# Expert-phase gather: ordering of the token-row loads into the four-slot staging ring, with expert tiles skipped at run time

A Trainium2 kernel in raw Bass for eight cores, reviewed for correctness before it was run.

## The reference

~~~python
import numpy as np
import jax
import jax.numpy as jnp
def _softmax(x, axis=-1):
    return jax.nn.softmax(x, axis=axis)
def _gelu(x):
    return jax.nn.gelu(x, approximate=True)
def _silu(x):
    return jax.nn.silu(x)
def _sigmoid(x):
    return jax.nn.sigmoid(x)
def _layernorm(x, axis=-1, eps=1e-5):
    m = jnp.mean(x, axis=axis, keepdims=True)
    v = jnp.var(x, axis=axis, keepdims=True)
    return (x - m) / jnp.sqrt(v + eps)
def _scatter_add(tgt, idx, src, axis=0):
    return tgt.at[idx].add(src)
def _segment_sum(src, seg, n):
    return jax.ops.segment_sum(src, seg, n)
kernel_name = 'mk_prb_d1_jaxref_1024_a22f3e'
def setup_inputs(seed: int = 0):
    np.random.seed(seed)
    _w = jnp.asarray
    def _L0_attn_setup():
        import jax, jax.numpy as jnp
        import numpy as np
        B, N, H = (4, 4096, 1024)
        NUM_HEADS = 16
        HEAD_DIM = H // NUM_HEADS
        EPS = 1e-05
        def _layernorm(x, g, b):
            mu = jnp.mean(x, axis=-1, keepdims=True)
            var = jnp.mean(jnp.square(x - mu), axis=-1, keepdims=True)
            return (x - mu) * jax.lax.rsqrt(var + EPS) * g + b
        key = jax.random.key(seed)
        ks = jax.random.split(key, 12)
        s = 0.02
        return {'x': jax.random.normal(ks[0], (B, N, H), dtype=jnp.float32), 'w_qkv': jax.random.normal(ks[1], (3 * H, H), dtype=jnp.float32) * s, 'b_qkv': jax.random.normal(ks[2], (3 * H,), dtype=jnp.float32) * s, 'w_g1': jax.random.normal(ks[3], (HEAD_DIM, H), dtype=jnp.float32) * s, 'b_g1': jax.random.normal(ks[4], (HEAD_DIM,), dtype=jnp.float32) * s, 'w_g2': jax.random.normal(ks[5], (H, HEAD_DIM), dtype=jnp.float32) * s, 'b_g2': jax.random.normal(ks[6], (H,), dtype=jnp.float32) * s, 'w_out': jax.random.normal(ks[7], (H, H), dtype=jnp.float32) * s, 'b_out': jax.random.normal(ks[8], (H,), dtype=jnp.float32) * s, 'ln_g': jnp.ones((H,), dtype=jnp.float32), 'ln_b': jnp.zeros((H,), dtype=jnp.float32)}
    _L0_attn_in = _L0_attn_setup()
    def _L0_ffn_setup():
        import jax, jax.numpy as jnp
        import numpy as np
        B, T, D, E, TOP_K = (4, 4096, 1024, 8, 2)
        CAPACITY_FACTOR = 1.5
        key = jax.random.key(seed)
        k1, k2, k3 = jax.random.split(key, 3)
        x = jax.random.normal(k1, (B, T, D), dtype=jnp.float32)
        Wr = jax.random.normal(k2, (E, D), dtype=jnp.float32) * 0.02
        We = jax.random.normal(k3, (E, D, D), dtype=jnp.float32) * 0.02
        return {'x': x, 'Wr': Wr, 'We': We}
    _L0_ffn_in = _L0_ffn_setup()
    _d = {
        "L0_attn_x": _L0_attn_in["x"],
        "L0_attn_w_qkv": _L0_attn_in["w_qkv"],
        "L0_attn_b_qkv": _L0_attn_in["b_qkv"],
        "L0_attn_w_g1": _L0_attn_in["w_g1"],
        "L0_attn_b_g1": _L0_attn_in["b_g1"],
        "L0_attn_w_g2": _L0_attn_in["w_g2"],
        "L0_attn_b_g2": _L0_attn_in["b_g2"],
        "L0_attn_w_out": _L0_attn_in["w_out"],
        "L0_attn_b_out": _L0_attn_in["b_out"],
        "L0_attn_ln_g": _L0_attn_in["ln_g"],
        "L0_attn_ln_b": _L0_attn_in["ln_b"],
        "L0_ffn_Wr": _L0_ffn_in["Wr"],
        "L0_ffn_We": _L0_ffn_in["We"],
    }
    _x0 = _d["L0_attn_x"]
    _d["L0_attn_x"] = jax.random.normal(jax.random.fold_in(jax.random.key(seed), 1), (8, 2048, 1024), dtype=_x0.dtype)
    del _x0
    return _d
def reference(L0_attn_x, L0_attn_w_qkv, L0_attn_b_qkv, L0_attn_w_g1, L0_attn_b_g1, L0_attn_w_g2, L0_attn_b_g2, L0_attn_w_out, L0_attn_b_out, L0_attn_ln_g, L0_attn_ln_b, L0_ffn_Wr, L0_ffn_We):
    def _L0_attn_ref(x, w_qkv, b_qkv, w_g1, b_g1, w_g2, b_g2, w_out, b_out, ln_g, ln_b):
        import jax, jax.numpy as jnp
        import numpy as np
        B, N, H = (4, 4096, 1024)
        NUM_HEADS = 16
        HEAD_DIM = H // NUM_HEADS
        EPS = 1e-05
        def _layernorm(x, g, b):
            mu = jnp.mean(x, axis=-1, keepdims=True)
            var = jnp.mean(jnp.square(x - mu), axis=-1, keepdims=True)
            return (x - mu) * jax.lax.rsqrt(var + EPS) * g + b
        b, n, hdim = x.shape
        qkv = jnp.einsum('bnh,oh->bno', x, w_qkv) + b_qkv
        q, k, v = jnp.split(qkv, 3, axis=-1)
        def split_heads(t):
            return t.reshape(b, n, NUM_HEADS, HEAD_DIM).transpose(0, 2, 1, 3)
        q, k, v = (split_heads(q), split_heads(k), split_heads(v))
        q = jax.nn.silu(q)
        k = jax.nn.softmax(k, axis=-2)
        if n <= HEAD_DIM:
            attn = jnp.einsum('bhnd,bhmd->bhnm', q, k)
            out = jnp.einsum('bhnm,bhmd->bhnd', attn, v)
        else:
            kv = jnp.einsum('bhnd,bhne->bhde', k, v)
            out = jnp.einsum('bhnd,bhde->bhne', q, kv)
        out = out.transpose(0, 2, 1, 3).reshape(b, n, hdim)
        out = _layernorm(out, ln_g, ln_b)
        gate_hidden = jnp.einsum('bnh,dh->bnd', x, w_g1) + b_g1
        gate = jax.nn.sigmoid(jnp.einsum('bnd,hd->bnh', gate_hidden, w_g2) + b_g2)
        out = out * gate
        out = jnp.einsum('bnh,oh->bno', out, w_out) + b_out
        return out
    def _L0_ffn_ref(x, Wr, We):
        import jax, jax.numpy as jnp
        import numpy as np
        B, T, D, E, TOP_K = (4, 4096, 1024, 8, 2)
        CAPACITY_FACTOR = 1.5
        Bb, Tt, Dd = x.shape
        Ee = Wr.shape[0]
        K = TOP_K
        C = int(Tt * K / Ee * CAPACITY_FACTOR) + 1
        logits = jnp.einsum('btd,ed->bte', x, Wr)
        top_vals, top_idx = jax.lax.top_k(logits, K)
        w = jax.nn.softmax(top_vals, axis=-1)
        flat_e = top_idx.reshape(Bb, Tt * K)
        oh = jax.nn.one_hot(flat_e, Ee, dtype=jnp.int32)
        pos_all = jnp.cumsum(oh, axis=1) - oh
        pos = jnp.take_along_axis(pos_all, flat_e[..., None], axis=-1)[..., 0]
        keep = pos < C
        b_idx = jnp.arange(Bb, dtype=jnp.int32)[:, None]
        dst = (b_idx * Ee + flat_e) * C + pos
        dst = jnp.where(keep, dst, Bb * Ee * C).reshape(-1)
        x_rep = jnp.repeat(x, K, axis=1).reshape(-1, Dd)
        buf = jnp.zeros((Bb * Ee * C, Dd), dtype=x.dtype).at[dst].add(x_rep, mode='drop')
        expert_in = buf.reshape(Bb, Ee, C, Dd)
        expert_out = jnp.einsum('becd,edf->becf', expert_in, We)
        gathered = jnp.take(expert_out.reshape(Bb * Ee * C, Dd), dst, axis=0, mode='fill', fill_value=0.0)
        gathered = gathered.reshape(Bb, Tt, K, Dd)
        out = jnp.einsum('btk,btkd->btd', w, gathered)
        return out
    x = L0_attn_x
    xn = _layernorm(x, axis=-1)
    x = x + _L0_attn_ref(xn, L0_attn_w_qkv, L0_attn_b_qkv, L0_attn_w_g1, L0_attn_b_g1, L0_attn_w_g2, L0_attn_b_g2, L0_attn_w_out, L0_attn_b_out, L0_attn_ln_g, L0_attn_ln_b) + _L0_ffn_ref(xn, L0_ffn_Wr, L0_ffn_We)
    return x
~~~

## The kernel before

This version failed with a data race:

~~~text
RaceCondition: Single-core race (core 0)
WRITE(stage) without proper synchronization with prior op WRITE(stage) that updates c_xg0 to 32, but this WRITE only waited on c_xg0 >= 16. Both are SDMA packets (numbered per (queue, engine) ring, over the whole run, in the order their producers registered them): prior is packets on SWDGE queue 0 (qPoolDynamic) engines 0,1,2,3,4,5,6,7,8,9,10,11,12,13,14,15 (#50 on engine 0); current is packets on SWDGE queue 0 (qPoolDynamic) engines 0,1,2,3,4,5,6,7,8,9,10,11,12,13,14,15 (#54 on engine 0): same ring (engine 0), but no packet from #50 up to (not including) #54 carries DMB or WB, and a bit on th [cut]
Prior Instruction I-7515 :  PL DMACopy out=[dt.bfloat16@stage_set:[[16384, 128], [1, 1024]]] in=[dt.bfloat16@xn_d_set:[[1024, 2048], [1, 1024]], dt.uint32@tabs_set+4:[[56, 128], [1, 1]], R[Pool_last_index]] queue=qPoolDynamic mode=Copy oob_is_err=True cce_op=AluOpType.bypass single_packet=False ant_dge_precooked=False  update:S[c_xg0]+=16
Current Instruction I-7527 :  PL DMACopy out=[dt.bfloat16@stage_set:[[16384, 128], [1, 1024]]] in=[dt.bfloat16@xn_d_set:[[1024, 2048], [1, 1024]], dt.uint32@tabs_set+8:[[56, 128], [1, 1]], R[Pool_last_index]] queue=qPoolDynamic mode=Copy oob_is_err=True cce_op=AluOpType.bypass single_packet=False ant_dge_precooked=False  update:S[c_xg0]+=16
~~~

~~~python
import contextlib
import numpy as np
import concourse.bass as bass
import concourse.mybir as mybir
from concourse.bass_utils import run_bass_kernel_spmd
F32 = mybir.dt.float32
BF16 = mybir.dt.bfloat16
U32 = mybir.dt.uint32
I32 = mybir.dt.int32
AF = mybir.ActivationFunctionType
ALU = mybir.AluOpType
AX = mybir.AxisListType
T = 2048
D = 1024
HC = 8
NT = 16
NB = 4
E = 8
CAP = 769
ET = 7
SE = ET * 128
NSLOT = E * SE
NJE = E * ET
EPS = 1e-5
class Count:
    def __init__(self, sem):
        self.sem = sem
        self.n = 0
    def up(self, k):
        self.n += k
        return (self, self.n)
class Lane:
    def __init__(self, sem):
        self.count = Count(sem)
        self.steps = []
        self.passed = {}
    def after(self, *toks):
        for tok in toks:
            if tok is None:
                continue
            c, v = tok
            if self.passed.get(c, 0) < v:
                self.passed[c] = v
                self.steps.append((None, c, v))
    def run(self, make, *toks, sig=True):
        self.after(*toks)
        if not sig:
            self.steps.append((make, None, 0))
            return None
        self.steps.append((make, self.count, 1))
        return self.count.up(1)
    def move(self, slot, out, in_, *toks):
        self.after(*toks)
        self.steps.append((lambda eng: eng.dma_start(out=out, in_=in_), slot, 16))
        return slot.up(16)
    @contextlib.contextmanager
    def when(self, key, floor):
        outer, known, at = self.steps, dict(self.passed), {}
        self.steps = []
        yield
        for make, c, v in self.steps:
            if make is not None and c is not None:
                at[c] = at.get(c, 0) + v
        skip = [(c, c.n - k, k) for c, k in at.items()]
        outer.append((("when", key, floor, self.steps, skip), None, 0))
        self.steps = outer
        self.passed = known
    def play(self, eng, steps=None, vals=None):
        for make, c, v in (self.steps if steps is None else steps):
            if make is None:
                eng.wait_ge(c.sem, v)
            elif isinstance(make, tuple) and make[0] == "read":
                vals = [eng.value_load(make[1][0:1, k:k + 1]) for k in range(E)]
            elif isinstance(make, tuple):
                _, key, floor, body, skip = make
                with eng.If(vals[key] > floor):
                    self.play(eng, body, vals)
                with eng.Else():
                    for d, base, k in skip:
                        if base > 0:
                            eng.wait_ge(d.sem, base)
                        eng.sem_inc(d.sem, k)
            elif c is None:
                make(eng)
            else:
                make(eng).then_inc(c.sem, v)
def build_nc():
    nc = bass.Bass("TRN2", target_bir_lowering=False)
    def din(n, s):
        return nc.dram_tensor(n, s, F32, kind="ExternalInput").ap()
    x_tm = din("x_tm", [T, D])
    wq_t = din("wq_t", [D, D])
    wk_t = din("wk_t", [D, D])
    wv_t = din("wv_t", [D, D])
    wo_t = din("wo_t", [D, D])
    wg1_t = din("wg1_t", [D, 64])
    wg2_t = din("wg2_t", [64, D])
    wr_t = din("wr_t", [D, E])
    we = din("we", [E, D, D])
    bq_d = din("bq_d", [128, HC])
    bk_d = din("bk_d", [128, HC])
    bg1_d = din("bg1_d", [64, 1])
    bg2_d = din("bg2_d", [128, HC])
    bv_d = din("bv_d", [128, D])
    bo_d = din("bo_d", [128, D])
    gam_d = din("gam", [128, HC])
    bet_d = din("bet", [128, HC])
    ltri_d = din("ltri", [128, 128])
    ident_d = din("ident", [128, 128])
    y = nc.dram_tensor("y", [T, D], F32, kind="ExternalOutput").ap()
    xn_d = nc.dram_tensor("xn_d", [T, D], BF16, kind="Internal").ap()
    tab_d = nc.dram_tensor("tab_d", [NSLOT + 128, 1], U32, kind="Internal").ap()
    eo_d = nc.dram_tensor("eo_d", [NSLOT + 128, D], BF16, kind="Internal").ap()
    with contextlib.ExitStack() as ctx:
        def sb(n, s, d):
            return ctx.enter_context(nc.sbuf_tensor(n, s, d))
        def counter(n):
            return Count(ctx.enter_context(nc.semaphore(n)))
        xnt = sb("xnt", [128, NT * D], BF16)
        vq = sb("vq", [128, NT * D], BF16)
        stage = sb("stage", [128, NT * D], BF16)
        wring = [sb(f"wr{i}", [128, HC * D], BF16) for i in range(3)]
        wlate = sb("wlate", [128, 2 * HC * D], BF16)
        wsl = [w[:] for w in wring] + [wlate[:, 0:HC * D], wlate[:, HC * D:2 * HC * D]]
        wv3 = [w.rearrange("p (c o) -> p c o", c=HC) for w in wsl]
        xnT = xnt[:].rearrange("p (c t) -> p c t", c=HC)
        zT = xnT
        v_sb = vq[:].rearrange("p (n d) -> p n d", n=NT)
        qT = vq[:].rearrange("p (c t) -> p c t", c=HC)
        def cut(region, at, n, d=BF16):
            k = 2 if d == F32 else 1
            a = region[:, at // 2: at // 2 + n * k]
            return a.bitcast(d) if d != BF16 else a
        KB = 1024
        xf = [cut(wlate, (16 + i * 4) * KB, D, F32) for i in range(4)]
        xhi = [cut(stage, i * 2 * KB, D) for i in range(4)]
        lo = [cut(stage, (8 + i * 2) * KB, D) for i in range(2)]
        xloT = [cut(stage, (12 + i * 2) * KB, D).rearrange("p (c k) -> p c k", c=HC)
                for i in range(2)]
        xnf = [cut(stage, (16 + i * 4) * KB, D, F32) for i in range(2)]
        xg = [cut(stage, i * 2 * KB, D) for i in range(4)]
        xgT = [cut(stage, (8 + i * 2) * KB, D).rearrange("p (c k) -> p c k", c=HC)
               for i in range(3)]
        eo = [cut(stage, (14 + i * 2) * KB, D) for i in range(3)]
        n_sb = [cut(stage, (20 + i * 2) * KB, D) for i in range(4)]
        gate = [cut(stage, (28 + i) * KB, 512) for i in range(2)]
        t1 = [cut(stage, (30 + i) * KB, 512) for i in range(2)]
        xb = [cut(vq, i * 4 * KB, D, F32) for i in range(5)]
        g0 = [cut(vq, (20 + i * 2) * KB, D) for i in range(2)]
        g1 = [cut(vq, (24 + i * 2) * KB, D) for i in range(2)]
        bo_sb = cut(vq, 28 * KB, D, F32)
        bv_sb = sb("bv_sb", [128, D], F32)
        gh = sb("gh", [64, T], BF16)
        wg1_sb = sb("wg1_sb", [128, HC, 64], BF16)
        wg2_sb = sb("wg2_sb", [64, D], BF16)
        wr_f = sb("wr_f", [128, HC, E], F32)
        wr_hl = sb("wr_hl", [128, HC, 2 * E], BF16)
        ident = sb("ident_sb", [128, 128], BF16)
        ltri = sb("ltri_sb", [128, 128], BF16)
        ones = sb("ones", [128, 128], BF16)
        bq_sb = sb("bq_sb", [128, HC], F32)
        bk_sb = sb("bk_sb", [128, HC], F32)
        bg1_sb = sb("bg1_sb", [64, 1], F32)
        bg2_sb = sb("bg2_sb", [128, HC], F32)
        gam_sb = sb("gam_sb", [128, HC], F32)
        bet_sb = sb("bet_sb", [128, HC], F32)
        eps_sb = sb("eps_sb", [128, 1], F32)
        half_sb = sb("half_sb", [128, 1], F32)
        bst = sb("bst", [128, 2, 2, 6], F32)
        mv = sb("mv", [128, 2, 2], F32)
        sd = sb("sd", [128, 2], F32)
        rs = sb("rs", [128, 2], F32)
        nmr = sb("nmr", [128, 2], F32)
        eT = [sb(f"eT{i}", [128, 512], BF16) for i in range(3)]
        e_sb = [sb(f"e_sb{i}", [128, 512], BF16) for i in range(2)]
        kv_sb = sb("kv_sb", [128, HC, 128], BF16)
        kacc = sb("kacc", [128, 128], F32)
        nm = sb("nm", [128, 32], F32)
        nb = sb("nb", [128, 32], F32)
        zs = sb("zs", [128, 32], F32)
        mn = sb("mn", [128, HC], F32)
        sbs = sb("sbs", [128, 32], F32)
        zw = sb("zw", [128, 4], F32)
        zt = sb("zt", [128, 1], F32)
        rz = sb("rz", [128, 1], F32)
        sr = sb("sr", [128, 4], F32)
        lr2 = sb("lr2", [128, NT, 2 * E], F32)
        lg = sb("lg", [128, NT, E], F32)
        mx = sb("mx", [128, NT, 8], F32)
        mi = sb("mi", [128, NT, 8], U32)
        ef = sb("ef", [128, 2, NT], F32)
        io_i = sb("io_i", [128, E], I32)
        io_f = sb("io_f", [128, E], F32)
        oh = sb("oh", [128, 2, NT * E], F32)
        hb = sb("hb", [128, NT * E], BF16)
        dd = sb("dd", [128, NT], F32)
        ex = sb("ex", [128, NT], F32)
        wt = sb("wt", [128, 2, NT], F32)
        ctmp = sb("ctmp", [128, 2, NT * E], F32)
        cpos = sb("cpos", [128, NT * E], F32)
        pos = sb("pos", [128, 2, NT], F32)
        over = sb("over", [128, 2, NT], F32)
        slot_f = sb("slot_f", [128, 2, NT], F32)
        away = sb("away", [128, 2, NT], F32)
        slot = sb("slot", [128, 2 * NT], U32)
        pz_i = sb("pz_i", [128, 2], I32)
        pz_f = sb("pz_f", [128, 2], F32)
        tid = sb("tid", [128, NT], I32)
        pos_i = sb("pos_i", [128, 2 * NT], I32)
        prow = sb("prow", [128, 2 * NT], I32)
        pcol = sb("pcol", [128, 2 * NT], I32)
        trow_f = sb("trow_f", [128, 2, NT], F32)
        tcol_f = sb("tcol_f", [128, 2, NT], F32)
        trow = sb("trow", [128, 2 * NT], U32)
        tabs = sb("tabs", [128, NJE], U32)
        tz = sb("tz", [128, NJE + 1], U32)
        cnt_i = sb("cnt_i", [128, E], I32)
        with nc.psum_tensor("PS", [128, 4096], F32) as PS:
            bank = [PS[:, 512 * b: 512 * (b + 1)] for b in range(8)]
            bankh = [b.bitcast(BF16) for b in bank]
            btok = [None] * 8
            PE = Lane(ctx.enter_context(nc.semaphore("s_pe")))
            DV = Lane(ctx.enter_context(nc.semaphore("s_dv")))
            AC = Lane(ctx.enter_context(nc.semaphore("s_ac")))
            GP = Lane(ctx.enter_context(nc.semaphore("s_gp")))
            SP = Lane(ctx.enter_context(nc.semaphore("s_sp")))
            def mm(out, l, r, start, stop, *toks, sig=False):
                return PE.run(lambda e: e.matmul(out, l, r, start=start, stop=stop),
                              *toks, sig=sig)
            def tr(out, in_, *toks, sig=False):
                return PE.run(lambda e: e.transpose(out, in_, ident[:]), *toks, sig=sig)
            def act(out, in_, func, *toks, bias=0.0, scale=1.0, acc=None):
                if acc is None:
                    return AC.run(lambda e: e.activation(out, in_, func, bias=bias, scale=scale),
                                  *toks)
                return AC.run(lambda e: e.activation(out, in_, func, bias=bias, scale=scale,
                                                     accum_out=acc), *toks)
            def tcopy(lane, out, in_, *toks):
                if lane is AC:
                    return AC.run(lambda e: e.copy(out, in_), *toks)
                return lane.run(lambda e: e.tensor_copy(out, in_), *toks)
            def tt(lane, out, a, b, op, *toks):
                return lane.run(lambda e: e.tensor_tensor(out, a, b, op), *toks)
            def ts(lane, out, a, s1, op0, s2, op1, *toks):
                if op1 is None:
                    return lane.run(lambda e: e.tensor_scalar(out, a, s1, None, op0=op0), *toks)
                return lane.run(lambda e: e.tensor_scalar(out, a, s1, s2, op0=op0, op1=op1),
                                *toks)
            def stt(lane, out, a, s, b, op0, op1, *toks):
                return lane.run(lambda e: e.scalar_tensor_tensor(out, a, s, b, op0=op0, op1=op1),
                                *toks)
            def mset(lane, out, v, *toks):
                return lane.run(lambda e: e.memset(out, v), *toks)
            c_small = counter("c_small")
            c_smal2 = counter("c_smal2")
            c_x = [counter(f"c_x{i}") for i in range(4)]
            c_w = [counter(f"c_w{i}") for i in range(5)]
            c_wb = counter("c_wb")
            c_xd = [counter(f"c_xd{i}") for i in range(4)]
            def load_x(t, *toks):
                return SP.move(c_x[t % 4], xf[t % 4], x_tm[128 * t:128 * (t + 1), :], *toks)
            x_tok = {t: load_x(t) for t in range(4)}
            for dst, src in ((wr_f[:], wr_t.rearrange("(c p) e -> p c e", p=128)),
                             (bk_sb[:], bk_d), (bq_sb[:], bq_d), (bg1_sb[:], bg1_d),
                             (bg2_sb[:], bg2_d), (gam_sb[:], gam_d), (bet_sb[:], bet_d),
                             (bv_sb[:], bv_d)):
                t_small = AC.move(c_small, dst, src)
            mset(DV, eps_sb[:], EPS)
            mset(DV, half_sb[:], -0.5)
            mset(DV, ones[:], 1.0)
            t_const = mset(DV, kv_sb[:], 0.0)
            t_zero = AC.move(counter("c_zero"), eo_d[NSLOT:NSLOT + 128, :],
                             kv_sb[:].rearrange("p c k -> p (c k)"), t_const)
            GP.move(c_smal2, ident[:], ident_d)
            GP.move(c_smal2, ltri[:], ltri_d)
            tk = {}
            t_sm2 = GP.move(c_smal2, wr_hl[:, :, 0:E], wr_t.rearrange("(c p) e -> p c e", p=128))
            def w_half(slot, src, h, *toks):
                return GP.move(c_w[slot] if h == 0 else c_wb, wv3[slot][:, :, 512 * h:512 * (h + 1)],
                               src.rearrange("(c p) o -> p c o", p=128)[:, :, 512 * h:512 * (h + 1)],
                               *toks)
            def w_load(slot, src, *toks):
                return GP.move(c_w[slot], wv3[slot], src.rearrange("(c p) o -> p c o", p=128), *toks)
            t_wv = [w_half(0, wv_t, 0), w_half(0, wv_t, 1)]
            GP.run(lambda e: e.iota(io_i[:], [[1, E]], base=0, channel_multiplier=0))
            GP.run(lambda e: e.iota(pz_i[:], [[0, 2]], base=NSLOT, channel_multiplier=1))
            t_iota = GP.run(lambda e: e.iota(tid[:], [[128, NT]], base=0, channel_multiplier=1))
            t_tz = mset(GP, tz[:], 0)
            tk["tab0"] = SP.move(counter("c_tz"), tab_d.rearrange("(p j) o -> p (j o)", p=128),
                                 tz[:], t_tz)
            t_wk = w_load(1, wk_t)
            c_wg = counter("c_wg")
            GP.move(c_wg, wg1_sb[:], wg1_t.rearrange("(c p) o -> p c o", p=128))
            t_wg = GP.move(c_wg, wg2_sb[:], wg2_t)
            t_wq = w_load(2, wq_t)
            t_wrlo = tt(DV, wr_hl[:, :, E:2 * E], wr_f[:], wr_hl[:, :, 0:E], ALU.subtract,
                        t_small, t_sm2)
            tcopy(DV, io_f[:], io_i[:], t_iota)
            t_iof = tcopy(DV, pz_f[:], pz_i[:])
            stat = {}
            xnf_tok = {}
            hi_tok = {}
            lo_tok = {}
            evh = {}
            evl = {}
            trl = {}
            trh = {}
            xd_tok = {}
            rt = {}
            v_tok = {}
            def h_stats(t):
                s = t % 2
                b0 = DV.run(lambda e: e.bn_stats(bst[:, s, 0, :], xf[t % 4][:, 0:512]),
                            x_tok[t], stat.get(t - 2))
                b1 = DV.run(lambda e: e.bn_stats(bst[:, s, 1, :], xf[t % 4][:, 512:1024]))
                m = DV.run(lambda e: e.bn_aggr(mv[:, s, :], bst[:, s, :, :].rearrange(
                    "p a b -> p (a b)")), b1)
                q = act(sd[:, s:s + 1], mv[:, s, 1:2], AF.Sqrt, m, t_const,
                        bias=eps_sb[:, 0:1])
                r = DV.run(lambda e: e.reciprocal(rs[:, s:s + 1], sd[:, s:s + 1]), q)
                n = ts(DV, nmr[:, s:s + 1], mv[:, s, 0:1], rs[:, s:s + 1], ALU.mult,
                       -1.0, ALU.mult, r)
                xnf_tok[t] = act(xnf[s], xf[t % 4], AF.Identity, n, lo_tok.get(t - 2),
                                 bias=nmr[:, s:s + 1], scale=rs[:, s:s + 1])
                stat[t] = xnf_tok[t]
                if t + 4 < NT:
                    x_tok[t + 4] = load_x(t + 4, xnf_tok[t])
            def h_hi(t):
                hi_tok[t] = tcopy(DV, xhi[t % 4], xnf[t % 2], xnf_tok[t], trh.get(t - 4),
                                  lo_tok.get(t - 4), xd_tok.get(t - 4))
                lo_tok[t] = tt(GP, lo[t % 2], xnf[t % 2], xhi[t % 4], ALU.subtract,
                               hi_tok[t], trl.get(t - 2))
                xd_tok[t] = SP.move(c_xd[t % 4], xn_d[128 * t:128 * (t + 1), :], xhi[t % 4],
                                    hi_tok[t])
            def h_trans(t, src, b, dst, tok, after):
                for c in range(HC):
                    p = tr(bankh[b][:, 128 * c:128 * (c + 1)], src[:, 128 * c:128 * (c + 1)],
                           tok, btok[b], t_sm2, sig=(c == HC - 1))
                btok[b] = tcopy(DV, dst, bankh[b].rearrange("p (c k) -> p c k", c=HC), p, after)
                return p, btok[b]
            def h_v(t):
                for h in range(2):
                    b = 3 + 2 * (t % 2) + h
                    for c in range(HC):
                        p = mm(bank[b], xnT[:, c, 128 * t:128 * (t + 1)],
                               wv3[0][:, c, 512 * h:512 * (h + 1)], c == 0, c == HC - 1,
                               t_wv[h], evh[t], btok[b], sig=(c == HC - 1))
                    v_tok[t] = btok[b] = tcopy(AC, v_sb[:, t, 512 * h:512 * (h + 1)], bank[b], p)
            def h_router(t):
                lgt = bank[7][:, 16 * t:16 * (t + 1)]
                for c in range(HC):
                    mm(lgt, xnT[:, c, 128 * t:128 * (t + 1)], wr_hl[:, c, :], c == 0, False,
                       t_wrlo)
                for c in range(HC):
                    rt[t] = mm(lgt[:, 0:E], xloT[t % 2][:, c, :], wr_hl[:, c, 0:E], False,
                               c == HC - 1, evl[t], sig=(c == HC - 1))
            h_stats(0)
            for s in range(NT + 1):
                if s + 1 < NT:
                    h_stats(s + 1)
                if s < NT:
                    h_hi(s)
                if s >= 1:
                    trl[s - 1], evl[s - 1] = h_trans(s - 1, lo[(s - 1) % 2], 2, xloT[(s - 1) % 2],
                                                     lo_tok[s - 1], rt.get(s - 3))
                    h_v(s - 1)
                if s < NT:
                    trh[s], evh[s] = h_trans(s, xhi[s % 4], s % 2, xnT[:, :, 128 * s:128 * (s + 1)],
                                        hi_tok[s], None)
                if s >= 1:
                    h_router(s - 1)
            t_xnT = evh[NT - 1]
            t_head_pe = rt[NT - 1]
            t_head_lo = evl[NT - 1]
            route = []
            def piece(f):
                route.append(f)
            def r_logits():
                a = tcopy(DV, lr2[:].rearrange("p n e -> p (n e)"), bank[7][:, 0:256], rt[NT - 1])
                btok[7] = a
                tk["lg"] = tt(DV, lg[:], lr2[:, :, 0:E], lr2[:, :, E:2 * E], ALU.add, a)
            piece(r_logits)
            def r_top(lo_t, hi_t):
                def f():
                    for t in range(lo_t, hi_t):
                        tk["mx"] = DV.run(lambda e, t=t: e.max(mx[:, t, :], lg[:, t, :]), tk["lg"])
                    for t in range(lo_t, hi_t):
                        tk["mi"] = DV.run(lambda e, t=t: e.max_index(mi[:, t, :], mx[:, t, :],
                                                                     lg[:, t, :]), tk["mx"])
                return f
            for q in range(4):
                piece(r_top(4 * q, 4 * q + 4))
            def r_onehot():
                for k in range(2):
                    a = tcopy(DV, ef[:, k, :], mi[:, :, k], tk["mi"])
                    tk["oh"] = tt(DV, oh[:, k, :].rearrange("p (n e) -> p n e", e=E),
                                  ef[:, k, :].rearrange("p (n o) -> p n o", o=1).broadcast_to(
                                      [128, NT, E]),
                                  io_f[:].rearrange("p (o e) -> p o e", o=1).broadcast_to(
                                      [128, NT, E]), ALU.is_equal, a, t_iof)
                tk["hb"] = tt(DV, hb[:], oh[:, 0, :], oh[:, 1, :], ALU.add, tk["oh"])
                tk["dd"] = tt(DV, dd[:], mx[:, :, 1], mx[:, :, 0], ALU.subtract)
            piece(r_onehot)
            def r_count():
                mm(bank[7][:, 0:128], ltri[:], hb[:], True, False, tk["hb"], btok[7], t_const)
                for s in range(1, NT):
                    p = mm(bank[7][:, 8 * s:128], ones[:], hb[:, 0:128 - 8 * s], False, s == NT - 1,
                           sig=(s == NT - 1))
                e = act(ex[:], dd[:], AF.Exp, tk["dd"])
                for s in range(NT):
                    q = mm(bank[7][:, 128:128 + E], ones[:], hb[:, 8 * s:8 * s + 8], s == 0,
                           s == NT - 1, sig=(s == NT - 1))
                tk["cp"] = tcopy(DV, cpos[:], bank[7][:, 0:128], p, q)
                btok[7] = tk["cnt"] = tcopy(DV, cnt_i[:], bank[7][:, 128:128 + E], q)
                a = ts(DV, wt[:, 0, :], ex[:], 1.0, ALU.add, None, None, e)
                a = DV.run(lambda e: e.reciprocal(wt[:, 0, :], wt[:, 0, :]), a)
                tk["wt"] = tt(DV, wt[:, 1, :], ex[:], wt[:, 0, :], ALU.mult, a)
            piece(r_count)
            def away_to(of, c, b):
                d = ts(DV, away[:], of[:], -1.0, ALU.mult, pz_f[:, 0:1], ALU.add, c, t_iof)
                d = tt(DV, away[:], away[:], over[:], ALU.mult, d, b)
                tk["aw"] = tt(DV, of[:], of[:], away[:], ALU.add, d)
                return of[:]
            def r_table():
                p3 = "p k n -> p (k n)"
                a = tcopy(DV, pos_i[:], pos[:].rearrange(p3), tk["pos"])
                b = DV.run(lambda e: e.tensor_single_scalar(pcol[:], pos_i[:], 7,
                                                            ALU.arith_shift_right), a)
                a = DV.run(lambda e: e.tensor_single_scalar(prow[:], pos_i[:], 127,
                                                            ALU.bitwise_and), a)
                a = tcopy(DV, trow_f[:].rearrange(p3), prow[:], a)
                b = tcopy(DV, tcol_f[:].rearrange(p3), pcol[:], b)
                b = stt(DV, tcol_f[:], ef[:], float(ET), tcol_f[:], ALU.mult, ALU.add, b)
                a = stt(DV, trow_f[:], trow_f[:], float(NJE), tcol_f[:], ALU.mult, ALU.add, a, b)
                tk["ti"] = tcopy(DV, trow[:], away_to(trow_f, a, tk["ov"]).rearrange(p3), tk["aw"])
            def r_slots():
                for k in range(2):
                    tk["ct"] = tt(DV, ctmp[:, k, :], oh[:, k, :], cpos[:], ALU.mult, tk["cp"])
                a = DV.run(lambda e: e.reduce_sum(
                    pos[:].rearrange("p k n -> p (k n)"),
                    ctmp[:].rearrange("p k (n e) -> p (k n) e", e=E), axis=AX.X), tk["ct"])
                tk["pos"] = a
                b = tk["ov"] = ts(DV, over[:], pos[:], float(CAP), ALU.is_ge, None, None, a)
                c = stt(DV, slot_f[:], ef[:], float(SE), pos[:], ALU.mult, ALU.add)
                tk["si"] = tcopy(DV, slot[:], away_to(slot_f, c, b).rearrange("p k n -> p (k n)"),
                                 tk["aw"])
            piece(r_slots)
            c_sc = counter("c_sc")
            def r_scatter():
                t_tab0 = tk["tab0"]
                for t in range(NT):
                    for k in range(2):
                        GP.after(tk["ti"], t_tab0)
                        col = k * NT + t
                        GP.steps.append((lambda e, t=t, col=col: e.indirect_dma_start(
                            out=tab_d, out_offset=bass.IndirectOffsetOnAxis(
                                ap=trow[:, col:col + 1], axis=0),
                            in_=tid[:, t:t + 1].bitcast(U32), in_offset=None), c_sc, 16))
                        tk["sc"] = c_sc.up(16)
                tk["tab"] = SP.move(counter("c_tab"), tabs[:],
                                    tab_d[0:NSLOT, :].rearrange("(p j) o -> p (j o)", p=128),
                                    tk["sc"])
            piece(r_table)
            piece(r_scatter)
            t_v = v_tok[NT - 1]
            NJ = HC * NB
            nb_tok = {}
            ex_tok = {}
            et_tok = {}
            kv_pe = {}
            kf_tok = {}
            for b in range(8):
                pass
            def k_proj(j):
                ch, b = j // NB, j % NB
                bk = j % 3
                for c in range(HC):
                    p = mm(bank[bk], wv3[1][:, c, 128 * ch:128 * (ch + 1)],
                           xnT[:, c, 512 * b:512 * (b + 1)], c == 0, c == HC - 1,
                           t_wk, t_xnT, btok[bk], sig=(c == HC - 1))
                a = DV.run(lambda e: e.tensor_reduce(nm[:, j:j + 1], bank[bk], AX.X, ALU.max,
                                                     negate=True), p)
                nb_tok[j] = ts(DV, nb[:, j:j + 1], nm[:, j:j + 1], bk_sb[:, ch:ch + 1],
                               ALU.subtract, bk_sb[:, ch:ch + 1], ALU.add, a, t_small)
                ex_tok[j] = act(eT[j % 3][:], bank[bk], AF.Exp, nb_tok[j], kv_tr.get(j - 3),
                                bias=nb[:, j:j + 1], acc=zs[:, j:j + 1])
                btok[bk] = ex_tok[j]
            kv_tr = {}
            def k_trans(j):
                bk = 3 + j % 2
                for i in range(4):
                    p = tr(bankh[bk][:, 128 * i:128 * (i + 1)], eT[j % 3][:, 128 * i:128 * (i + 1)],
                           ex_tok[j], btok[bk], sig=(i == 3))
                kv_tr[j] = p
                et_tok[j] = btok[bk] = tcopy(DV, e_sb[j % 2][:], bankh[bk][:, 0:512], p,
                                             kv_pe.get(j - 2))
            def k_kv(j):
                ch, b = j // NB, j % NB
                bk = 5 + ch % 2
                for i in range(4):
                    p = mm(bank[bk][:, 128 * b:128 * (b + 1)], e_sb[j % 2][:, 128 * i:128 * (i + 1)],
                           v_sb[:, 4 * b + i, 128 * ch:128 * (ch + 1)], i == 0, i == 3,
                           et_tok[j], t_v, btok[bk] if b == 0 else None, sig=(i == 3))
                kv_pe[j] = p
                if b == NB - 1:
                    k_final(ch, bk, p)
            def k_final(ch, bk, p):
                q = slice(NB * ch, NB * ch + NB)
                a = DV.run(lambda e: e.tensor_reduce(mn[:, ch:ch + 1], nm[:, q], AX.X, ALU.min),
                           kf_tok.get(ch - 1))
                s = act(sbs[:, q], nm[:, q], AF.Exp, a, bias=mn[:, ch:ch + 1], scale=-1.0)
                a = tt(DV, zw[:], sbs[:, q], zs[:, q], ALU.mult, s)
                a = DV.run(lambda e: e.reduce_sum(zt[:], zw[:], axis=AX.X), a)
                a = DV.run(lambda e: e.reciprocal(rz[:], zt[:]), a)
                a = ts(DV, sr[:], sbs[:, q], rz[:, 0:1], ALU.mult, None, None, a)
                a = ts(DV, kacc[:], bank[bk][:, 0:128], sr[:, 0:1], ALU.mult, None, None, a, p)
                for b in range(1, NB):
                    a = stt(DV, kacc[:], bank[bk][:, 128 * b:128 * (b + 1)], sr[:, b:b + 1],
                            kacc[:], ALU.mult, ALU.add, a)
                btok[bk] = a
                for h in range(2):
                    r = slice(64 * h, 64 * h + 64)
                    kf_tok[ch] = tt(DV, kv_sb[r, ch, r], kacc[r, r],
                                    bv_sb[r, 128 * ch + 64 * h:128 * ch + 64 * h + 64], ALU.add,
                                    a, t_zero, t_small)
            for j in range(NJ + 3):
                if j < NJ:
                    k_proj(j)
                if 2 <= j < NJ + 2:
                    k_trans(j - 2)
                if j >= 3:
                    k_kv(j - 3)
                if route and j >= 1:
                    route.pop(0)()
            t_kv = kf_tok[HC - 1]
            q_tok = {}
            for j in range(NJ):
                oc, b = j // NB, j % NB
                bk = j % 4
                for c in range(HC):
                    p = mm(bank[bk], wv3[2][:, c, 128 * oc:128 * (oc + 1)],
                           xnT[:, c, 512 * b:512 * (b + 1)], c == 0, c == HC - 1,
                           t_wq, btok[bk], sig=(c == HC - 1))
                q_tok[j] = btok[bk] = act(qT[:, oc, 512 * b:512 * (b + 1)], bank[bk], AF.Silu, p,
                                          bias=bq_sb[:, oc:oc + 1])
            t_q = q_tok[NJ - 1]
            g_tok = {}
            for b in range(NB):
                bk = 4 + b % 2
                for c in range(HC):
                    p = mm(bank[bk][0:64, :], wg1_sb[:, c, :], xnT[:, c, 512 * b:512 * (b + 1)],
                           c == 0, c == HC - 1, t_wg, btok[bk], sig=(c == HC - 1))
                g_tok[b] = btok[bk] = ts(DV, gh[:, 512 * b:512 * (b + 1)], bank[bk][0:64, :],
                                         bg1_sb[:, 0:1], ALU.add, None, None, p, t_small)
            t_xn_free = p
            t_we = {}
            we_free = {}
            def load_we(e, slot, *toks):
                t_we[e] = w_load(slot, we[e:e + 1, :, :].rearrange("e a b -> (e a) b"), *toks)
            wslot = {}
            order = [3, 4, 0, 1, 2]
            for e in range(E):
                wslot[e] = order[e % 5]
            load_we(0, 3)
            load_we(1, 4, stat[NT - 1])
            load_we(2, 0, v_tok[NT - 1])
            load_we(3, 1, kv_pe[NJ - 1])
            load_we(4, 2, t_xn_free)
            n_tok = {}
            ntr = {}
            at_stat = {}
            z_tok = None
            gi = 0
            zsig = {}
            zmul = {}
            def a_out(t):
                b, i, s = t // 4, t % 4, t % 2
                for h in range(2):
                    bk = 2 * s + h
                    for c in range(4):
                        ch = 4 * h + c
                        p = mm(bank[bk][:, 128 * c:128 * (c + 1)], qT[:, ch, 128 * t:128 * (t + 1)],
                               kv_sb[:, ch, :], True, True, t_q, t_kv, btok[bk], sig=(c == 3))
                    m = DV.run(lambda e, h=h, bk=bk: e.bn_stats(bst[:, s, h, :], bank[bk]), p)
                m = DV.run(lambda e: e.bn_aggr(mv[:, s, :], bst[:, s, :, :].rearrange(
                    "p a b -> p (a b)")), m, at_stat.get(t - 2))
                a = ts(DV, sd[:, s:s + 1], mv[:, s, 1:2], EPS, ALU.add, None, None, m)
                r = tt(GP, rs[:, s:s + 1], sd[:, s:s + 1], half_sb[:], ALU.pow, a)
                n = ts(DV, nmr[:, s:s + 1], mv[:, s, 0:1], rs[:, s:s + 1], ALU.mult,
                       -1.0, ALU.mult, r)
                n_tok[t] = act(n_sb[i], PS[:, 1024 * s:1024 * (s + 1)], AF.Identity, n,
                               ntr.get(b - 1), lo_tok[NT - 1], t_head_pe, bias=nmr[:, s:s + 1], scale=rs[:, s:s + 1])
                at_stat[t] = n_tok[t]
                btok[2 * s] = btok[2 * s + 1] = n_tok[t]
                return p
            for b in range(NB):
                for i in range(4):
                    t_qfree = a_out(4 * b + i)
                for c in range(HC):
                    bk = 4 + gi % 2
                    g2 = gi % 2
                    p = mm(bank[bk], wg2_sb[0:64, 128 * c:128 * (c + 1)],
                           gh[:, 512 * b:512 * (b + 1)], True, True, g_tok[NB - 1], btok[bk],
                           sig=True)
                    zsig[gi] = btok[bk] = act(gate[g2], bank[bk], AF.Sigmoid, p, zmul.get(gi - 2),
                                              bias=bg2_sb[:, c:c + 1])
                    bk = 6 + gi % 2
                    for i in range(4):
                        p = tr(bankh[bk][:, 128 * i:128 * (i + 1)], n_sb[i][:, 128 * c:128 * (c + 1)],
                               n_tok[4 * b + i], btok[bk], sig=(i == 3))
                    ntr[b] = p
                    btok[bk] = ts(DV, t1[g2], bankh[bk][:, 0:512], gam_sb[:, c:c + 1], ALU.mult,
                                  bet_sb[:, c:c + 1], ALU.add, p, zmul.get(gi - 2))
                    zmul[gi] = tt(DV, zT[:, c, 512 * b:512 * (b + 1)], t1[g2], gate[g2], ALU.mult,
                                  btok[bk], zsig[gi], t_xn_free)
                    gi += 1
            t_z = zmul[gi - 1]
            c_xg = [counter(f"c_xg{i}") for i in range(4)]
            c_eo = [counter(f"c_eo{i}") for i in range(3)]
            xg_tok = {}
            xtr = {}
            xgt_tok = {}
            mo_pe = {}
            eo_tok = {}
            st_tok = {}
            def row0(j):
                return (j // ET) * SE + (j % ET) * 128
            lanes = (PE, DV, AC, SP)
            for lane in lanes:
                lane.after(tk["cnt"])
                lane.steps.append((("read", cnt_i), None, 0))
            SURE = 4
            @contextlib.contextmanager
            def tile(j, *on):
                with contextlib.ExitStack() as st:
                    if j % ET >= SURE:
                        for lane in on:
                            st.enter_context(lane.when(j // ET, 128 * (j % ET)))
                    yield
            def m_load(j):
                m_load_now(j)
            def m_trans(j):
                with tile(j, PE, AC):
                    m_trans_now(j)
            def m_out(j):
                with tile(j, PE, DV, AC, SP):
                    p = m_out_now(j)
                e = j // ET
                if j % ET == ET - 1:
                    if e + 5 < E:
                        load_we(e + 5, wslot[e], p)
                    elif e + 5 == E:
                        tk["wo_slot"] = wslot[e]
                        tk["wo"] = w_load(wslot[e], wo_t, p)
            def m_load_now(j):
                GP.after(tk["tab"], xtr.get(j - 4), *[xd_tok[t] for t in range(NT - 4, NT)])
                GP.steps.append((lambda e: e.indirect_dma_start(
                    out=xg[j % 4], out_offset=None, in_=xn_d,
                    in_offset=bass.IndirectOffsetOnAxis(ap=tabs[:, j:j + 1], axis=0)),
                    c_xg[j % 4], 16))
                xg_tok[j] = c_xg[j % 4].up(16)
            def m_trans_now(j):
                bk = j % 2
                for c in range(HC):
                    p = tr(bankh[bk][:, 128 * c:128 * (c + 1)], xg[j % 4][:, 128 * c:128 * (c + 1)],
                           xg_tok[j], btok[bk], sig=(c == HC - 1))
                xtr[j] = p
                xgt_tok[j] = btok[bk] = tcopy(AC, xgT[j % 3],
                                              bankh[bk].rearrange("p (c k) -> p c k", c=HC), p,
                                              mo_pe.get(j - 3))
            def m_out_now(j):
                e = j // ET
                for h in range(2):
                    bk = 2 + 2 * (j % 3) + h
                    for c in range(HC):
                        p = mm(bank[bk], xgT[j % 3][:, c, :],
                               wv3[wslot[e]][:, c, 512 * h:512 * (h + 1)], c == 0, c == HC - 1,
                               t_we[e], xgt_tok[j], btok[bk], sig=(c == HC - 1))
                    lane = DV if h == 0 else AC
                    eo_tok[(j, h)] = btok[bk] = tcopy(lane, eo[j % 3][:, 512 * h:512 * (h + 1)],
                                                      bank[bk], p, st_tok.get(j - 3))
                mo_pe[j] = p
                st_tok[j] = SP.move(c_eo[j % 3], eo_d[row0(j):row0(j) + 128, :], eo[j % 3],
                                    eo_tok[(j, 0)], eo_tok[(j, 1)])
                return p
            for j in range(4):
                m_load(j)
            m_trans(0)
            for j in range(NJE):
                if j + 1 < NJE:
                    m_trans(j + 1)
                if j + 4 < NJE:
                    m_load(j + 4)
                m_out(j)
            t_st = [st_tok[NJE - 1], st_tok[NJE - 2], st_tok[NJE - 3]]
            c_xb = [counter(f"c_xb{i}") for i in range(5)]
            c_g0 = [counter(f"c_g0{i}") for i in range(2)]
            c_g1 = [counter(f"c_g1{i}") for i in range(2)]
            c_y = [counter(f"c_y{i}") for i in range(5)]
            t_bo = SP.move(counter("c_bo"), bo_sb, bo_d, t_qfree)
            xb_tok = {}
            xo_tok = {}
            ga = {}
            gb = {}
            r1 = {}
            y_tok = {}
            fin = {}
            def gather(done, dst, col, *toks):
                GP.after(*toks)
                GP.steps.append((lambda e: e.indirect_dma_start(
                    out=dst, out_offset=None, in_=eo_d,
                    in_offset=bass.IndirectOffsetOnAxis(ap=slot[:, col:col + 1], axis=0)),
                    done, 16))
                return done.up(16)
            def o_fetch(t):
                xb_tok[t] = SP.move(c_xb[t % 5], xb[t % 5], x_tm[128 * t:128 * (t + 1), :],
                                    t_qfree, y_tok.get(t - 5))
                ga[t] = gather(c_g0[t % 2], g0[t % 2], t, t_qfree, tk["si"], t_zero, *t_st,
                               r1.get((t - 2, 0)))
                gb[t] = gather(c_g1[t % 2], g1[t % 2], NT + t, r1.get((t - 2, 1)))
                xo_tok[t] = tt(GP, xb[t % 5], xb[t % 5], bo_sb, ALU.add, xb_tok[t], t_bo)
            def o_sum(t):
                a = stt(DV, xb[t % 5], g0[t % 2], wt[:, 0, t:t + 1], xb[t % 5], ALU.mult, ALU.add,
                        ga[t], xo_tok[t], tk["wt"])
                r1[(t, 0)] = a
                r1[(t, 1)] = stt(DV, xb[t % 5], g1[t % 2], wt[:, 1, t:t + 1], xb[t % 5], ALU.mult,
                                 ALU.add, gb[t], a)
            o_fetch(0)
            o_fetch(1)
            for t in range(NT):
                o_sum(t)
                if t + 2 < NT:
                    o_fetch(t + 2)
                s = t % 4
                for h in range(2):
                    bk = 2 * s + h
                    for c in range(HC):
                        p = mm(bank[bk], zT[:, c, 128 * t:128 * (t + 1)],
                               wv3[tk["wo_slot"]][:, c, 512 * h:512 * (h + 1)], c == 0, c == HC - 1,
                               tk["wo"], t_z, btok[bk], sig=(c == HC - 1))
                a = tt(DV, xb[t % 5], PS[:, 1024 * s:1024 * (s + 1)], xb[t % 5], ALU.add,
                       p, r1[(t, 1)])
                btok[2 * s] = btok[2 * s + 1] = a
                y_tok[t] = AC.move(c_y[t % 5], y[128 * t:128 * (t + 1), :], xb[t % 5], a)
            for t in range(NT - 5, NT):
                AC.after(y_tok[t])
            with nc.Block() as block:
                @block.tensor
                def _(eng):
                    PE.play(eng)
                @block.vector
                def _(eng):
                    DV.play(eng)
                @block.scalar
                def _(eng):
                    AC.play(eng)
                @block.sync
                def _(eng):
                    SP.play(eng)
                @block.gpsimd
                def _(eng):
                    GP.play(eng)
    return nc
_NC_CACHE = None
def kernel(L0_attn_x, L0_attn_w_qkv, L0_attn_b_qkv, L0_attn_w_g1, L0_attn_b_g1,
           L0_attn_w_g2, L0_attn_b_g2, L0_attn_w_out, L0_attn_b_out, L0_attn_ln_g,
           L0_attn_ln_b, L0_ffn_Wr, L0_ffn_We):
    global _NC_CACHE
    def f(a):
        return np.asarray(a, np.float32)
    def tr(a):
        return np.ascontiguousarray(f(a).T)
    def cols(a):
        return np.ascontiguousarray(f(a).reshape(HC, 128).T)
    def rows(a):
        return np.ascontiguousarray(np.broadcast_to(f(a)[None, :], (128, D)))
    x = f(L0_attn_x)
    w_qkv = f(L0_attn_w_qkv)
    b_qkv = f(L0_attn_b_qkv)
    shared = {
        "wq_t": tr(w_qkv[0:D]),
        "wk_t": tr(w_qkv[D:2 * D]),
        "wv_t": tr(w_qkv[2 * D:3 * D]),
        "wg1_t": tr(L0_attn_w_g1),
        "wg2_t": tr(L0_attn_w_g2),
        "wo_t": tr(L0_attn_w_out),
        "wr_t": tr(L0_ffn_Wr),
        "we": np.ascontiguousarray(f(L0_ffn_We)),
        "bq_d": cols(b_qkv[0:D]),
        "bk_d": cols(b_qkv[D:2 * D]),
        "bv_d": rows(b_qkv[2 * D:3 * D]),
        "bg1_d": np.ascontiguousarray(f(L0_attn_b_g1)[:, None]),
        "bg2_d": cols(L0_attn_b_g2),
        "bo_d": rows(L0_attn_b_out),
        "gam": cols(L0_attn_ln_g),
        "bet": cols(L0_attn_ln_b),
        "ltri": np.triu(np.ones((128, 128), np.float32), 1),
        "ident": np.eye(128, dtype=np.float32),
    }
    in_maps = []
    for b in range(8):
        m = dict(shared)
        m["x_tm"] = np.ascontiguousarray(x[b])
        in_maps.append(m)
    if _NC_CACHE is None:
        _NC_CACHE = build_nc()
    res = run_bass_kernel_spmd(_NC_CACHE, in_maps, core_ids=list(range(8)))
    return np.stack([np.asarray(r["y"], np.float32) for r in res.results], axis=0)
~~~

## The change

The kernel computes layernorm, linear attention with a gate, and a top-2 mixture of experts on one batch row per core. Expert tiles beyond the fourth run only if the expert's token count reaches them; a skipped engine raises its semaphores by the amount the body would have. The gathers into the `xg` ring are always issued, so each one now also waits for the completion of the previous gather into the same slot, besides waiting for the transposes that read it.

~~~diff
--- before.py
+++ after.py
@@ -652,9 +652,9 @@
                     elif e + 5 == E:
                         tk["wo_slot"] = wslot[e]
                         tk["wo"] = w_load(wslot[e], wo_t, p)
             def m_load_now(j):
-                GP.after(tk["tab"], xtr.get(j - 4), *[xd_tok[t] for t in range(NT - 4, NT)])
+                GP.after(tk["tab"], xg_tok.get(j - 4), xtr.get(j - 4), *[xd_tok[t] for t in range(NT - 4, NT)])
                 GP.steps.append((lambda e: e.indirect_dma_start(
                     out=xg[j % 4], out_offset=None, in_=xn_d,
                     in_offset=bass.IndirectOffsetOnAxis(ap=tabs[:, j:j + 1], axis=0)),
                     c_xg[j % 4], 16))
~~~

## The check

The check is the build for the chip, then a run in the instruction-level simulator with its race detector on. The run must end, and the outputs must be finite and agree with the reference within bounds. The ways it can end:

A. it passes
B. a data race: two accesses to the same memory (SBUF, PSUM or DRAM) that nothing orders, a PSUM bank conflict among them
C. a semaphore race: a wait that different increments can meet, or an increment or clear that is not ordered with a wait and can change what the wait sees
D. deadlock or hang: instructions wait on each other for ever, whether the build finds the cycle, the simulator stops, or the run times out
E. NaN or inf turns up in an output or on the way
F. wrong values: finite, but they differ from the reference by more than the check allows
G. a read of memory that was never written or still holds another tile's data, or an access out of bounds
H. the build refuses the kernel: no space, an operand or instruction that the hardware rules do not allow, or a check of the builder such as low-precision accumulation
I. the chip stops the program with an error

## The review, before the run

**The reported race and the edit.** Gathers are issued for all 56 tiles, but `m_trans(j)` is conditional when `j % ET >= 4`. If PE skips tile 4, its else branch only does `eng.wait_ge(d.sem, base)` on its own semaphore and `eng.sem_inc(d.sem, k)`. `xtr[4]` is then met although nobody waited for `c_xg0 >= 32`. Gather 8 could overwrite gather 4 in flight.

The new term `xg_tok.get(j - 4)` makes GP itself wait for `16 * (j // 4)` on `c_xg[j % 4]`. For j=8 that is 32, exactly the missing value. For j=0..3 the lookup gives `None` and `after` drops it. The index names the same slot. GP is never inside a `when`, so its `passed` cache is valid.

**Readers of xg.** A running tile's transposes wait for `xg_tok[j]`, and the next gather waits for `xtr[j-4]`. A skipped tile has no reader, and `base` covers every earlier PE signal. From j=11, `xtr[7]` may be elided because `load_we(5)` already waited for the later `m_out(6)` token. This is sound because PE completes in order and a skip arm raises PE's count only after waiting for `base`.

**Same pattern elsewhere.**
- `xgT[j%3]`: AC writes after `mo_pe[j-3]`. If j-3 was skipped, PE's base wait covers the reads of j-6, which had waited for AC's write. Safe.
- `eo[j%3]`: DV and AC wait for `st_tok[j-3]`. On a skip, SP waits for `c_eo` to reach base before adding 16, so the store of j-6 has landed. Safe.
- Weight slots: `load_we(e + 5, ...)` waits for the PE token of the expert's last tile. If that tile is skipped, base still covers the last real reads. The old load was awaited by the four unconditional tiles. `wo` goes to slot 1 after tile 27. Safe.
- PSUM: banks 0–1 hold transposes read by AC. Banks 2–7 hold outputs read by DV (h=0) or AC (h=1). Each write waits for `btok`; the skip path raises that token only after earlier instructions on the lane complete. Safe.

**Semaphore counts.** `skip` uses `c.n - k`, taken when the body closes. PE adds 1 then 2 per tile, AC 1 and 1, DV 1, `c_eo` 16. Both arms end at the same value. `passed` is restored after the body, so waits inside it are not trusted outside. `c_eo` ends at 304, 304 and 288; the last three store tokens name exactly those values.

**Deadlock.** The new wait depends only on a gather GP already issued. Every lane reads the same `cnt_i`, so arms agree. GP issues `m_load(j+4)` before the weight load that waits for `m_out(j)`, so PE has tiles ahead. No cycle found.

**Output phase.** `xb`, `g0`, `g1` and `bo_sb` reuse `vq` after `t_qfree`. `ga[t]` and `gb[t]` wait for the DV use two trips back, `xb` for `y_tok[t-5]`. PSUM pairs wait for `btok`. Safe.

**Unwritten memory.** Skipped tiles leave `eo_d` rows unwritten. A tile is skipped only when count ≤ 128·(j%7), so no kept slot points there; drops go to rows `NSLOT+p`, zeroed by `t_zero`. Unused table entries are 0, so padded gathers read token 0.

**Numerics.** CAP 769 matches int(2048·2/8·1.5)+1. The exclusive prefix and the two-way softmax match the reference. The split bf16 router leaves errors near 1e-6, so a top-2 flip is rare.

**Least trust.** The skip arms on DV, AC and SP deserve it. The earlier run may have stopped before SP raised `c_eo` by hand. Gathers 53–55 may also never be awaited by PE when their tiles are skipped. Nothing touches `stage` afterwards, and the output phase gives them ample time to land.

Chances: A 0.76, B 0.08, C 0.03, D 0.02, E 0.02, F 0.05, G 0.02, H 0.01, I 0.01.
Forecast: A.

## The result

The version passed the check.

## Why

**What the earlier run shows.** The two printed versions differ in one line. The earlier one stopped at a write after write on `stage`. The prior gather reads `tabs_set+4` and raises `c_xg0` to 32. The current gather reads `tabs_set+8` and had only waited for `c_xg0 >= 16`.

With `tabs[:, j:j + 1]` and `xg[j % 4]`, these are gathers 4 and 8. Both write `xg[0]`, and gathers 0, 4 and 8 take `c_xg0` to 16, 32 and 48.

**Why the old token was not enough.** Gather 8 waited for `xtr[4]`. When tile 4 runs, PE waits for `xg_tok[4]` before its transposes, so `xtr[4]` implies `c_xg0 >= 32`. But `4 % ET` equals `SURE`, so tile 4 is conditional.

In the skip arm PE does only `eng.wait_ge(d.sem, base)` on its own semaphore, then `eng.sem_inc(d.sem, k)`. The PE count reaches `xtr[4]` and nobody has waited for the gather. The reported wait of 16 fits that path. The report also says the shared ring does not order the two writes.

**Why the new line closes it.** `GP.after(tk["tab"], xg_tok.get(j - 4), xtr.get(j - 4), ...)` makes the issuing lane wait for the previous gather into the same slot. For trip j the value is 16·(j // 4): 16 for j=4, 32 for j=8, 208 for j=55.

For j=0..3 the lookup returns `None` and `after` passes over it. `m_load` stands outside `tile`, so no skip arm can drop this wait. It names only gathers already issued earlier on the same lane, so it closes no cycle.

**Why both tokens are needed.** `xg_tok` orders write after write. `xtr` orders the new write after the transposes that read the slot. Keeping only `xg_tok` would let a gather overwrite a tile PE is still reading. Using `j - 5` would name another slot's counter and leave the reported pair open. Both slips: not run.

**The other skip arms.**
- On a skip SP waits for `c_eo` to reach `base` before it adds 16 by hand. So `st_tok.get(j-3)` still implies that the store of tile j-6 has landed before DV and AC write `eo[j%3]`.
- On a skip PE's own base wait covers the reads of tile j-6, so AC may rewrite `xgT[j%3]` after `mo_pe.get(j-3)`.
- `self.passed = known` drops waits made inside a body, so `after` does not leave out a later wait of that lane because of one that may have been skipped.
- Both arms leave equal counts. The three `c_eo` counters end at 304, 304 and 288, the values held in `t_st`.

**Skipped rows.** A tile is skipped only if the count is at most 128·(j % 7). No kept slot then lies in its rows of `eo_d`. Dropped tokens point to rows from `NSLOT`, which `t_zero` has cleared.

**What is not settled.** The pass does not say which tiles each core skipped, so it does not show that every arm of tiles 4, 5 and 6 was taken for every expert. Other token counts are not run.

## On a chip

No run on a chip is shown. The added wait is needed there too, since the Trainium skill's page "DMA: Bandwidth & Descriptors" says that two DMAs on one queue and engine may finish their writes out of order, and that the order a kernel author has is the completion semaphore at its full count. Nothing shown tells how the run-time branches, the hand-raised DMA counter `c_eo` or the router's near ties behave on silicon.

## The review in hindsight

The forecast was right. The deciding step was to ask what a skipped PE tile really proves: its else arm raises PE's count without any wait on `c_xg0`. The review then computed the new wait as 32 for j=8, "exactly the missing value", and checked that GP never stands inside a `when`. It also carried the same question to `xgT`, `eo`, the weight slots and PSUM instead of stopping at the reported pair.

One weak step is the remark on gathers 53–55: "the output phase gives them ample time to land". Time is not an order. Those three gathers may have no waiter on PE when their tiles are skipped. The sound part of the argument is the other half of the same passage: nothing touches `stage` afterwards.

The statement that router errors are "near 1e-6" was not worked out. On that point the pass shows only that the outputs agreed within the bounds on this input.

## What to carry to other kernels

When a consumer can be skipped at run time and its semaphore is raised by hand, its token no longer implies the waits that stood inside its body. For each ring slot filled unconditionally, list the write-after-write order apart from the write-after-read order, and let the issuing engine itself wait for the previous fill. Sharing a DMA queue does not supply that order. Then ask of every other hand-raised token which earlier accesses it still covers.
